# A change to a kernel

A Trainium2 kernel in raw Bass. Each change is traced through the code before it is run; then its result is given, and at the end why.

## The inputs

From the reference program:

~~~python
kernel_name = 'mk_adaln_d1_jaxref_r8_2bd802'
~~~

The reference program's inputs, by name, type and shape:

~~~text
L0_attn_x: float32 [8, 512, 128]
L0_attn_Wqkv: float32 [384, 128]
L0_attn_bqkv: float32 [384]
L0_attn_Wout: float32 [128, 128]
L0_attn_bout: float32 [128]
L0_attn_gamma: float32 [128]
L0_attn_beta: float32 [128]
L0_ffn_ln1_w: float32 [128]
L0_ffn_ln1_b: float32 [128]
L0_ffn_w_qkv: float32 [128, 384]
L0_ffn_w_proj: float32 [128, 128]
L0_ffn_ln2_w: float32 [128]
L0_ffn_ln2_b: float32 [128]
L0_ffn_gate_w: float32 [128, 8]
L0_ffn_gate_b: float32 [8]
L0_ffn_w1: float32 [8, 128, 512]
L0_ffn_w2: float32 [8, 512, 128]
L0_c: float32 [8, 128]
L0_wmod: float32 [128, 768]
~~~

## The kernel

This version passes the check below. Parts that the changes do not touch are left out, as marked.

~~~python
import concourse.bass as bass
from concourse import mybir
from contextlib import ExitStack
F32 = mybir.dt.float32
BF16 = mybir.dt.bfloat16
I32 = mybir.dt.int32
U32 = mybir.dt.uint32
ALU = mybir.AluOpType
ACT = mybir.ActivationFunctionType
AX = mybir.AxisListType.X
P = 128
B = 8
L = 512
D = 128
H = 16
E = D // H
C = L // P
T = B * C
NE = 8
# ... lines 20 to 25 left out
S = H // 2
# ... lines 27 to 49 left out
def adaln_kernel(nc, x, wqkv, bqkv, wout, bout, gamma, beta, ln1_w, ln1_b, w_qkv, w_proj,
# ... lines 51 to 58 left out
    with top:
        def sb(name, shape, dt=F32, ctx=top):
            return ctx.enter_context(nc.sbuf_tensor(name, shape, dt))
# ... lines 62 to 64 left out
        k.x_all = sb("x_all", [P, T * D])
        k.v_all = sb("v_all", [P, T * D])
        k.fq_all = sb("fq_all", [P, B * L])
        k.h_all = sb("h_all", [P, T * D])
# ... lines 69 to 92 left out
        k.halfneg = sb("halfneg", [P, C])
# ... lines 94 to 108 left out
def setup_phase(nc, k):
    with ExitStack() as ctx:
        def sb(name, shape, dt=F32):
            return ctx.enter_context(nc.sbuf_tensor(name, shape, dt))
        def sem(name):
            return ctx.enter_context(nc.semaphore(name))
# ... lines 115 to 159 left out
        with nc.Block() as block:
            @block.sync
            def _(sp):
# ... lines 163 to 165 left out
                for i in range(4):
                    sp.dma_start(k.tiles(k.x_all[:], T)[:, i * C * 2:(i + 1) * C * 2, :],
# ... lines 168 to 176 left out
            def _(pool):
                pool.memset(k.halfneg[:], -0.5)
# ... lines 179 to 187 left out
            def _(act):
                act.wait_ge(s_c, 48)
                act.activation(c_exp[:], c_raw[:], ACT.Exp, scale=-1.0).then_inc(s_e, 1)
                act.wait_ge(s_v, 1)
                for half in range(2):
                    ones = k.ks[0][64 * half + 32:64 * half + 64, half]
                    act.activation(ones, ones, ACT.Copy, bias=1.0)
                act.wait_ge(s_m, 2)
                act.activation(mrow[:, 2, :], k.bank[3][0:B, 2 * D:3 * D], ACT.Copy, bias=1.0).then_inc(s_mr, 1)
# ... lines 197 to 213 left out
            def _(dve):
# ... lines 215 to 227 left out
                done(dve.tensor_tensor(c_silu[:], c_raw[:], c_rec[:], ALU.mult))
# ... lines 229 to 246 left out
                done(dve.tensor_scalar(sgn[:], gates, 0.0, 2.0, ALU.is_ge, ALU.mult))
# ... lines 248 to 250 left out
                done(dve.tensor_tensor(mag[:], gates, sgn[:], ALU.mult))
# ... lines 252 to 254 left out
                dve.tensor_tensor(mrow[:, 4, :], mag[:, 1], sgn[:, 1], ALU.mult).then_inc(s_mr, 1)
                done(dve.tensor_tensor(mag[:, 0], mag[:, 0], sgn[:, 0], ALU.mult))
                after()
                dve.tensor_tensor(mrow[:, 0, :], mag[:, 0], gamma_r[:], ALU.mult).then_inc(s_mr, 1)
                dve.tensor_tensor(mrow[:, 1, :], mag[:, 0], beta_r[:], ALU.mult).then_inc(s_mr, 1)
# ... lines 260 to 274 left out
def late_loads(nc, sp, k, sem):
# ... lines 276 to 291 left out
    with nc.allow_non_contiguous_dma("columns of gains and shifts"):
# ... lines 293 to 300 left out
    body(0, True, False)
    with eng.Fori(1, B // 2 - 1) as it:
        body(it, False, False)
    body(B // 2 - 1, False, True)
U4 = 4
def part(parts, u, z, i):
    return parts[:, (6 * u + 3 * z + i) * L:(6 * u + 3 * z + i + 1) * L]
def store_parts(sp, k, parts, it, u, s_p3, s_ps):
    sp.wait_ge(s_p3, it * 2 * U4 + 2 * u + 4)
    sp.dma_start(k.parts_dram[bass.ds(it * U4 + u, 1)].rearrange("b z p l -> p (b z) l"),
                 k.tiles(parts[:, u * 6 * L:(u + 1) * 6 * L], 6)).then_inc(s_ps[u], 16)
STACK_LOADS = [(side, half, i) for i in range(3) for side in range(2) for half in range(2)]
N_STACK = len(STACK_LOADS) * 16
def load_stack(sp, k, u, b, side, half, i):
    rows, first = 3 - i, (0, 3, 5)[i]
    r = 64 * half + E * first
    dst = (k.ks[u][r:r + E * rows, half] if side else k.qs[u][r:r + E * rows]).rearrange("p s l -> p (s l)")
    src = k.parts_dram[bass.ds(b, 1)].rearrange("b (z i) (h e s) l -> z i h (b e) (s l)", z=2, h=2, e=E)[side]
    src = src[0:rows, half] if side else src[i:i + 1, half].to_broadcast([rows, E, S * L])
    sp.dma_start(dst, src).then_inc(k.s_stk[u], 16)
def norm_stats(dve, k, st, mv, ve, src, s_st, s_mv, s_ve, rounds):
    N = U4 * C
    dve.memset(k.spare[:, 0:1], 0.0)
    for u in range(U4 + 2):
        if u < U4:
            for i in range(u * C, u * C + C):
                dve.bn_stats(st[:, i, :], src(i)).then_inc(s_st, 1)
        if 1 <= u <= U4:
            dve.wait_ge(s_st, rounds * N + u * C)
            dve.memset(k.spare[:, u:u + 1], 0.0)
            for i in range((u - 1) * C, u * C):
                dve.bn_aggr(mv[:, i, :], st[:, i, :]).then_inc(s_mv, 1)
        if u >= 2:
# ... lines 334 to 342 stand in the diff
        def sb(name, shape, dt=F32):
            return ctx.enter_context(nc.sbuf_tensor(name, shape, dt))
        def sem(name):
            return ctx.enter_context(nc.semaphore(name))
        st = sb("a_st", [P, N, 6])
# ... lines 348 to 353 stand in the diff
        rl = sb("a_rl", [P, 2, L])
        parts = sb("a_parts", [P, U4 * 6 * L], BF16)
        r1 = sb("a_r1", [P, 2, L])
        fk = sb("a_fk", [P, U4, L])
        s_st, s_mv, s_ve, s_rs = sem("a_stats"), sem("a_means"), sem("a_variances"), sem("a_rstd")
        s_xn, s_tr, s_ht = sem("a_normed"), sem("a_transposed"), sem("a_h_ready")
# ... lines 360 to 365 stand in the diff
            @block.sync
            def _(sp):
                late = late_loads(nc, sp, k, s_late)
                for u in range(U4):
                    sp.sem_inc(s_ps[u], 16)
                with sp.Fori(0, B // U4) as it:
                    for u in range(U4):
                        store_parts(sp, k, parts, it, u, s_p3, s_ps)
                for b in range(2):
                    sp.wait_ge(s_ps[b], 32)
                    for load in STACK_LOADS:
                        load_stack(sp, k, b, b, *load)
                for u in range(U4):
                    sp.wait_ge(s_ps[u], 16 * (B // U4) + 16)
                sp.wait_ge(s_late, 16 * late)
            @block.vector
            def _(dve):
# ... lines 383 to 396 stand in the diff
                            dve.wait_ge(s_pj, it * 2 * U4 + n + 1)
                            dve.wait_ge(s_ex, it * 2 * U4 + n + 1)
                            dve.tensor_scalar(rl[:, z, :], k.bank[4 + 2 * (u % 2) + z][:], k.bq2[:, 2 + z:3 + z],
                                              FEAT_EPS, ALU.add, ALU.max).then_inc(s_rl, 1)
                        for z in range(2):
                            n = 2 * u + z
                            dve.wait_ge(s_rl, it * 2 * U4 + n + 1)
                            if z == 0:
                                f = k.fq_all[:, bass.ds(it * (U4 * L) + u * L, L)]
                            else:
                                f = fk[:, u, :]
                                if u == 0:
                                    dve.wait_ge(s_kt, it * U4 + 1)
                            dve.scalar_tensor_tensor(f, ex[:, z, :], 1.0, rl[:, z, :],
                                                     ALU.min, ALU.add).then_inc(s_ph, 1)
                        for z in range(2):
                            n = 2 * u + z
                            dve.wait_ge(s_ph, it * 2 * U4 + n + 1)
                            dve.wait_ge(s_p1, it * 2 * U4 + n + 1)
                            f = k.fq_all[:, bass.ds(it * (U4 * L) + u * L, L)] if z == 0 else fk[:, u, :]
                            dve.wait_ge(s_p3, it * 2 * U4 + n + 1)
                            dve.tensor_tensor(r1[:, z, :], f,
                                              part(parts, u, z, 0),
                                              ALU.subtract).then_inc(s_r1, 1)
                    features(0)
                    features(1)
                    for u in range(U4):
                        dve.wait_ge(s_v, it * U4 + u + 1)
                        dve.tensor_tensor(k.tiles(k.v_all[:, bass.ds(it * (N * D) + u * C * D, C * D)], C),
                                          k.tiles(k.bank[u][:], C), k.rep(k.BV, C), ALU.add).then_inc(s_vc, 1)
                    features(2)
                    features(3)
            @block.gpsimd
            def _(pool):
                pool.sem_inc(s_p3, 2)
                with pool.Fori(0, B // U4) as it:
                    for u in range(U4):
                        rstd(pool, k, rs, ve, u, s_ve, s_rs, it)
                    for n in range(2 * U4):
                        u, z = n // 2, n % 2
                        pool.wait_ge(s_p2, it * 2 * U4 + n + 1)
                        pool.tensor_tensor(part(parts, u, z, 2),
                                           r1[:, z, :],
                                           part(parts, u, z, 1),
                                           ALU.subtract).then_inc(s_p3, 1)
# ... lines 442 to 449 stand in the diff
                    def features(u):
                        for z in range(2):
                            act.wait_ge(s_pj, it * 2 * U4 + 2 * u + z + 1)
                            act.activation(ex[:, z, :], k.bank[4 + 2 * (u % 2) + z][:], ACT.Exp,
                                           bias=k.bq2[:, z:z + 1]).then_inc(s_ex, 1)
                        for z in range(2):
                            n = 2 * u + z
                            f = k.fq_all[:, bass.ds(it * (U4 * L) + u * L, L)] if z == 0 else fk[:, u, :]
                            act.wait_ge(s_ph, it * 2 * U4 + n + 1)
                            if z == 0:
                                act.wait_ge(s_ps[u], it * 16 + 16)
                            act.activation(part(parts, u, z, 0),
                                           f, ACT.Copy).then_inc(s_p1, 1)
                        for z in range(2):
                            n = 2 * u + z
                            act.wait_ge(s_r1, it * 2 * U4 + n + 1)
                            act.activation(part(parts, u, z, 1),
                                           r1[:, z, :], ACT.Copy).then_inc(s_p2, 1)
                    for u in range(U4):
                        features(u)
                    for u in range(U4):
                        act.wait_ge(s_kt, it * U4 + u + 2)
                        act.activation(k.h_all[:, bass.ds(it * (N * D) + u * C * D, C * D)], k.bank[u][:],
# ... lines 473 to 479 stand in the diff
                        for c in range(C):
                            i = u * C + c
                            pe.wait_ge(s_xn, it * N + i + 1)
                            pe.transpose(k.bank[u][:, c * P:(c + 1) * P], xn[:, i * D:(i + 1) * D],
                                         k.ident).then_inc(s_tr, 1)
                    def qk(u):
                        pe.wait_ge(s_ht, it * U4 + u + 1)
                        if u >= 2:
                            pe.wait_ge(s_rl, it * 2 * U4 + 2 * (u - 1))
                        for z in range(2):
                            pe.matmul(k.bank[4 + 2 * (u % 2) + z][:], k.wlt[:, z * D:(z + 1) * D],
                                      ht[:, u * L:(u + 1) * L], start=True, stop=True).then_inc(s_pj, 1)
                    qk(0)
                    qk(1)
                    for u in range(U4):
                        pe.wait_ge(s_ht, it * U4 + u + 1)
                        for c in range(C):
                            last = pe.matmul(k.bank[u][:, c * P:(c + 1) * P],
                                             ht[:, u * L + c * P:u * L + (c + 1) * P],
                                             k.wlt[:, 2 * D:3 * D], start=True, stop=True)
                        last.then_inc(s_v, 1)
                    qk(2)
                    qk(3)
                    for u in range(U4):
                        pe.wait_ge(s_vc, it * U4 + u + 1)
                        pe.wait_ge(s_ph, it * 2 * U4 + 2 * u + 2)
                        for c in range(C):
                            last = pe.transpose(k.bank[u][:, c * P:(c + 1) * P], fk[:, u, c * P:(c + 1) * P], k.ident)
                        last.then_inc(s_kt, 1)
                    pe.wait_ge(s_kc, it * U4 + U4)
R4 = 4
def linear_attend(nc, k):
    with ExitStack() as ctx:
        def sb(name, shape, dt=F32):
            return ctx.enter_context(nc.sbuf_tensor(name, shape, dt))
        def sem(name):
            return ctx.enter_context(nc.semaphore(name))
# ... lines 517 to 528 left out
        s_nm, s_nt, s_tr, s_de = sem("b_numerators"), sem("b_numerators_out"), sem("b_turned"), sem("b_denominators")
# ... lines 530 to 537 left out
        with nc.Block() as block:
            @block.sync
            def _(sp):
                for u in range(2):
                    sp.dma_start(kt[u][:], k.h_all[:, u * C * D:(u + 1) * C * D]).then_inc(s_ktl[u], 16)
                with sp.Fori(1, B // 2) as it:
                    for u in range(2):
                        sp.wait_ge(s_nm, it * (2 * NU) + (u - 1) * NU)
                        sp.dma_start(kt[u][:], k.h_all[:, bass.ds(it * (2 * C * D) + u * C * D, C * D)]).then_inc(s_ktl[u], 16)
# ... lines 547 to 549 left out
            def _(pe):
# ... lines 551 to 570 left out
                def numerators(b, u, n):
                    c, g = n // G, n % G
                    cols = slice(g * P, (g + 1) * P)
                    if g == 0:
                        wait(pe, s_nt, b * C + c - 1)
                    if c:
                        if g == 0:
                            wait(pe, s_sp, b * (C - 1) + c)
                        pe.matmul(b_nm[c % 2][:, cols], spad[u][:, c - 1, cols],
                                  k.fq_all[:, bass.ds(b * L + c * P, P)], start=True, stop=False,
                                  skip_group_check=True)
                    wait(pe, s_am, b * NU + n + 1)
                    for j in range(GH):
                        last = pe.matmul(b_nm[c % 2][VW * j:VW * j + E + 1, cols], vp[u][:, c, GH * g + j, :],
# ... lines 585 to 587 left out
                def turn(q, c):
# ... lines 589 to 592 left out
                    last.then_inc(s_tr, 1)
# ... lines 594 to 636 left out
            def _(dve):
                def masked(b, n):
                    wait(dve, s_at, b * NU + n + 1)
                    wait(dve, s_nm, b * NU + n - R4 + 1)
                    dve.tensor_tensor(am[:, n % R4, :, :], k.tiles(b_at[n % 2][:], GH), k.rep(k.causal, GH),
                                      ALU.mult).then_inc(s_am, 1)
                def state(b, u, c):
                    wait(dve, s_sm, b * (C - 1) + c + 1)
                    dve.tensor_tensor(spad[u][:, c, :].rearrange("p (h w) -> p h w", h=H)[:, :, 0:E + 1],
                                      b_state[:, 0:H * (E + 1)].rearrange("p (h w) -> p h w", h=H),
                                      k.hmask.unsqueeze(2).to_broadcast([P, H, E + 1]),
                                      ALU.mult).then_inc(s_sp, 1)
                def normalise(q, c):
                    wait(dve, s_tr, q + 1)
                    heads = b_tr[:].rearrange("p (h w) -> p h w", h=H)
                    dve.tensor_scalar(den[:, c % 2, :], heads[:, :, E], EPS, None, ALU.add).then_inc(s_de, 1)
                    wait(dve, s_de, q + 1)
                    dve.reciprocal(den[:, c % 2, :], den[:, c % 2, :]).then_inc(s_rc, 1)
                    wait(dve, s_rc, q + 1)
                    dve.tensor_tensor(on[:, c % 2, :].rearrange("p (h e) -> p h e", h=H), heads[:, :, 0:E],
                                      den[:, c % 2, :].unsqueeze(2).to_broadcast([P, H, E]),
                                      ALU.mult).then_inc(s_on, 1)
                def output(b):
                    wait(dve, s_y, b * C + C)
                    dve.tensor_tensor(k.tiles(k.v_all[:, bass.ds(b * (C * D), C * D)], C), k.tiles(b_y[:], C),
                                      k.rep(k.BO, C), ALU.add).then_inc(s_yc, 1)
                def body(it, first, last):
                    for u in range(2):
                        b = it * 2 + u
                        first_b, last_b = first and u == 0, last and u == 1
                        for n in range(NU):
                            c, g = n // G, n % G
                            masked(b, n)
                            if g == 0 and not (first_b and c < 2):
                                normalise(b * C + c - 2, (c - 2) % C)
# ... lines 672 to 683 left out
                for c in (C - 2, C - 1):
                    normalise((B - 1) * C + c, c)
                output(B - 1)
            @block.scalar
            def _(act):
                def values(b, u):
                    wait(act, s_nm, (b - 1) * NU)
                    act.activation(vp[u][:, :, :, 0:E], k.v_all[:, bass.ds(b * (C * D), C * D)]
                                   .rearrange("p (c h e) -> p c h e", c=C, h=H), ACT.Copy).then_inc(s_vp, 1)
                def numerators_out(q, c):
                    wait(act, s_nm, (q + 1) * G)
                    wait(act, s_tr, q - 1)
                    act.activation(nt[:, c % 2, :], b_nm[c % 2][:], ACT.Copy).then_inc(s_nt, 1)
                def output_out(q, c):
                    wait(act, s_oT, q + 1)
                    act.activation(ot[:, c % 2, :], b_ot[:, 0:P], ACT.Copy).then_inc(s_oc, 1)
                def body(it, first, last):
                    for u in range(2):
                        b = it * 2 + u
                        for c in range(C):
                            q = b * C + c
                            if c == 0 and not (last and u == 1):
                                values(b + 1, 1 - u)
                            numerators_out(q, c)
                            if not (first and u == 0 and c == 0):
                                output_out(q - 1, (c - 1) % C)
                values(0, 0)
                paired(act, body)
                output_out(B * C - 1, C - 1)
def softmax_prepare(nc, k):
    N = U4 * C
    with ExitStack() as ctx:
        def sb(name, shape, dt=F32):
            return ctx.enter_context(nc.sbuf_tensor(name, shape, dt))
        def sem(name):
            return ctx.enter_context(nc.semaphore(name))
        st = sb("c_st", [P, N, 6])
# ... lines 721 to 726 stand in the diff
        r1 = sb("c_r1", [P, 2, L])
        parts = sb("c_parts", [P, U4 * 6 * L], BF16)
        s_st, s_mv, s_ve, s_rs = sem("c_stats"), sem("c_means"), sem("c_variances"), sem("c_rstd")
        s_z, s_t1, s_ln, s_xn = sem("c_x_shifted"), sem("c_scaled"), sem("c_layernorms"), sem("c_normed")
# ... lines 731 to 736 stand in the diff
            def _(sp):
                for u in range(U4):
                    sp.sem_inc(s_ps[u], 16)
                with sp.Fori(0, B // U4) as it:
                    for u in range(U4):
                        store_parts(sp, k, parts, it, u, s_p3, s_ps)
                for b in range(1):
                    sp.wait_ge(s_ps[b], 32)
                    for load in STACK_LOADS:
                        load_stack(sp, k, b, b, *load)
                for u in range(U4):
                    sp.wait_ge(s_ps[u], 16 * (B // U4) + 16)
            def tile_at(a, it, i):
                return a[:, bass.ds(it * (N * D) + i * D, D)]
            @block.vector
            def _(dve):
                with dve.Fori(0, B // U4) as it:
                    for m, (src, dst, gain) in enumerate(((k.v_all, k.x_all, k.G_OF), (k.x_all, k.h_all, k.CB_OF))):
                        norm_stats(dve, k, st, mv[:, m], ve, lambda i: tile_at(src, it, i),
                                   s_st, s_mv, s_ve, it * 3 + m)
                        for i in range(N):
                            row = k.mod4[:, bass.ds(it * (U4 * D) + gain + (i // C) * D, D)]
                            dve.scalar_tensor_tensor(tmp[:, i * D:(i + 1) * D], tile_at(src, it, i), mv[:, m, i, 0:1],
                                                     row, ALU.subtract, ALU.mult).then_inc(s_t1, 1)
                        for i in range(N):
                            if i % C == 0:
                                dve.wait_ge(s_rs, (it * 3 + m) * U4 + i // C + 1)
                                dve.wait_ge(s_t1, (it * 2 + m) * N + i + C)
                                if m == 0:
                                    dve.wait_ge(s_z, it * U4 + i // C + 1)
                            shift = (tile_at(k.x_all, it, i) if m == 0 else
                                     k.mod4[:, bass.ds(it * (U4 * D) + k.SB_OF + (i // C) * D, D)])
                            dve.scalar_tensor_tensor(tile_at(dst, it, i), tmp[:, i * D:(i + 1) * D], rs[:, m, i:i + 1],
                                                     shift, ALU.mult, ALU.add).then_inc(s_ln, 1)
# ... lines 771 to 781 stand in the diff
                            dve.wait_ge(s_p1, it * 2 * U4 + n + 1)
                            dve.wait_ge(s_p3, it * 2 * U4 + n + 1)
                            dve.tensor_tensor(r1[:, z, :], k.bank[4 + 2 * (u % 2) + z][:],
                                              part(parts, u, z, 0),
                                              ALU.subtract).then_inc(s_r1, 1)
            @block.gpsimd
            def _(pool):
                pool.sem_inc(s_p3, 2)
                with pool.Fori(0, B // U4) as it:
                    for u in range(U4):
                        xu = k.tiles(k.x_all[:, bass.ds(it * (N * D) + u * C * D, C * D)], C)
                        pool.tensor_tensor(xu, xu, k.mod4[:, bass.ds(it * (U4 * D) + k.B_OF + u * D, D)]
                                           .unsqueeze(1).to_broadcast([P, C, D]), ALU.add).then_inc(s_z, 1)
                        rstd(pool, k, rs[:, 0], ve, u, s_ve, s_rs, it * 3)
                    for m in range(1, 3):
                        for u in range(U4):
                            rstd(pool, k, rs[:, m], ve, u, s_ve, s_rs, it * 3 + m)
                    for n in range(2 * U4):
                        u, z = n // 2, n % 2
                        pool.wait_ge(s_p2, it * 2 * U4 + n + 1)
                        pool.tensor_tensor(part(parts, u, z, 2),
                                           r1[:, z, :],
                                           part(parts, u, z, 1),
                                           ALU.subtract).then_inc(s_p3, 1)
            @block.scalar
# ... lines 807 to 813 stand in the diff
                    for u in range(U4):
                        for z in range(2):
                            act.wait_ge(s_pj, it * 2 * U4 + 2 * u + z + 1)
                            if z == 0:
                                act.wait_ge(s_ps[u], it * 16 + 16)
                            act.activation(part(parts, u, z, 0),
                                           k.bank[4 + 2 * (u % 2) + z][:], ACT.Copy).then_inc(s_p1, 1)
                        for z in range(2):
                            act.wait_ge(s_r1, it * 2 * U4 + 2 * u + z + 1)
                            act.activation(part(parts, u, z, 1),
                                           r1[:, z, :], ACT.Copy).then_inc(s_p2, 1)
                        act.wait_ge(s_v, it * U4 + u + 1)
                        act.activation(k.v_all[:, bass.ds(it * (N * D) + u * C * D, C * D)], k.bank[u][:],
                                       ACT.Copy).then_inc(s_vc, 1)
            @block.tensor
            def _(pe):
                with pe.Fori(0, B // U4) as it:
                    for u in range(U4):
                        if u == 0:
                            pe.wait_ge(s_vc, it * U4 + 1)
                        pe.wait_ge(s_xn, it * N + (u + 1) * C)
                        for c in range(C):
                            i = u * C + c
                            last = pe.transpose(k.bank[u][:, c * P:(c + 1) * P], xn[:, i * D:(i + 1) * D], k.ident)
                        last.then_inc(s_tr, 1)
                    for u in range(U4):
                        pe.wait_ge(s_ht, it * U4 + u + 1)
                        if u >= 2:
                            pe.wait_ge(s_r1, it * 2 * U4 + 2 * (u - 1))
                        for z in range(2):
                            pe.matmul(k.bank[4 + 2 * (u % 2) + z][:], k.wsm[:, z * D:(z + 1) * D],
                                      ht[:, u * L:(u + 1) * L], start=True, stop=True).then_inc(s_pj, 1)
                        for c in range(C):
# ... lines 847 to 849 left out
def softmax_attend(nc, k):
    with ExitStack() as ctx:
        def sb(name, shape, dt=F32):
            return ctx.enter_context(nc.sbuf_tensor(name, shape, dt))
        def sem(name):
            return ctx.enter_context(nc.semaphore(name))
# ... lines 856 to 874 left out
        with nc.Block() as block:
# ... lines 876 to 900 left out
            def _(pool):
                def body(it, first, last):
                    for u in range(2):
                        b = it * 2 + u
                        wait(pool, s_pv, (b - 1) * (G * C))
                        for c in range(C):
                            pool.tensor_copy(vp[u][:, c, :, 0:E],
                                             k.v_all[:, bass.ds(b * (C * D) + c * D, D)].rearrange("p (h e) -> p h e", h=H)
# ... lines 909 to 999 left out
            def _(dve):
# ... lines 1001 to 1005 left out
                def normalise(i, n):
                    c, f = i % G, n - G
                    heads = b_misc[:].rearrange("p (h w) -> p h w", h=H)
                    wait(dve, s_ft, f + 1)
                    dve.reciprocal(den[:, c % 2, :], heads[:, :, E]).then_inc(s_fr, 1)
                    wait(dve, s_fr, f + 1)
                    dve.tensor_tensor(on[:, c % 2, :].rearrange("p (h e) -> p h e", h=H), heads[:, :, 0:E],
                                      den[:, c % 2, :].unsqueeze(2).to_broadcast([P, H, E]), ALU.mult).then_inc(s_fo, 1)
                def add(i, n):
                    f = n - G
                    wait(dve, s_fp, f + 1)
                    y = k.h_all[:, bass.ds(f * D, D)]
                    dve.tensor_tensor(y, y, b_misc[:, 0:P], ALU.add).then_inc(s_fh, 1)
                def body(it, first, last):
                    for i in range(NG):
# ... lines 1021 to 1023 left out
                        for kt in range(C):
# ... lines 1025 to 1029 left out
                            if kt == 2 and behind:
                                normalise(i, n)
# ... lines 1032 to 1040 left out
                for c in range(C):
                    normalise(c, B * G + c)
                    add(c, B * G + c)
            @block.scalar
            def _(act):
                def probs(i, n, kt, x):
# ... lines 1047 to 1049 left out
                    act.activation(pt[:, kt % 2, x, :], b_s[x][:], ACT.Exp, scale=SCALE).then_inc(s_e, 1)
                def maxima_out(i, n):
                    wait(act, s_mt, n + 1)
                    wait(act, s_row[i % 2], (n - i % 2) * 16)
                    act.activation(mt[:, i % 2, :], b_misc[0:4 * C, 0:P], ACT.Copy, scale=-1.0).then_inc(s_mc, 1)
# ... lines 1055 to 1064 left out
                            probs(i, n, kt, 0)
                            if kt == 1 and not (last and i + 1 >= NG):
                                maxima_out(i + 1, n + 1)
                            if kt == 3 and not (first and i < G):
                                output_out(i, n)
                            probs(i, n, kt, 1)
                            if kt == 0 and not (first and i == 0):
                                numerators_out(i - 1, n - 1)
                maxima_out(0, 0)
                paired(act, body)
                numerators_out(NG - 1, B * G - 1)
                for c in range(C):
                    output_out(c, B * G + c)
def route_phase(nc, k):
    with ExitStack() as ctx:
        def sb(name, shape, dt=F32):
            return ctx.enter_context(nc.sbuf_tensor(name, shape, dt))
        k.token_u = sb("e_token_u", [P, MT], U32)
        k.expert_i = sb("e_expert_i", [P, MT], I32)
        k.w1_all = sb("e_w1", [P, NE * HID])
        k.w2_all = sb("e_w2", [P, NE * HID])
        k.s_w = ctx.enter_context(nc.semaphore("e_weights_in"))
        gate(nc, k)
        sort_tokens(nc, k)
        run_experts(nc, k)
        add_experts(nc, k)
def gate(nc, k):
    N = U4 * C
    with ExitStack() as ctx:
        def sb(name, shape, dt=F32):
            return ctx.enter_context(nc.sbuf_tensor(name, shape, dt))
        def sem(name):
            return ctx.enter_context(nc.semaphore(name))
# ... lines 1098 to 1108 stand in the diff
            @block.sync
            def _(sp):
                for u in range(U4):
                    sp.sem_inc(s_cp[u], 16)
                with sp.Fori(0, B // U4) as it:
                    for u in range(U4):
                        sp.wait_ge(s_xn, it * N + (u + 1) * C)
                        sp.dma_start(k.xn_dram[bass.ds((it * N + u * C) * P, C * P), :].rearrange("(c p) d -> p c d", p=P),
                                     k.tiles(xn[:, u * C * D:(u + 1) * C * D], C)).then_inc(s_cp[u], 16)
                for e in range(NE):
                    sp.dma_start(k.w1_all[:, e * HID:(e + 1) * HID], k.w1[e]).then_inc(k.s_w, 16)
                    sp.dma_start(k.w2_all[:, e * HID:(e + 1) * HID].rearrange("p (c d) -> p c d", c=HC),
                                 k.w2[e].rearrange("(c p) d -> p c d", p=P)).then_inc(k.s_w, 16)
                for u in range(U4):
                    sp.wait_ge(s_cp[u], 16 * (B // U4) + 16)
            @block.vector
            def _(dve):
# ... lines 1126 to 1153 stand in the diff
                        for c in range(C):
                            i = u * C + c
                            last = pe.transpose(k.bank[u][:, c * P:(c + 1) * P], xn[:, i * D:(i + 1) * D], k.ident)
                        last.then_inc(s_tr, 1)
                    turn(0)
                    for u in range(U4):
                        if u + 1 < U4:
                            turn(u + 1)
                        pe.wait_ge(s_ht, it * U4 + u + 1)
                        for c in range(C):
                            pe.matmul(k.bank[4][:, bass.ds((it * N + u * C + c) * NE, NE)],
                                             ht[:, u * L + c * P:u * L + (c + 1) * P], k.gatew[:],
                                             start=True, stop=True)
def sort_tokens(nc, k):
    with ExitStack() as ctx:
        def sb(name, shape, dt=F32):
            return ctx.enter_context(nc.sbuf_tensor(name, shape, dt))
        def sem(name):
            return ctx.enter_context(nc.semaphore(name))
        logits = sb("f_logits", [P, T, NE])
        mx = sb("f_mx", [P, T])
        eq = sb("f_eq", [P, T, NE])
        oh = sb("f_onehot", [P, T, NE])
        tot = sb("f_tot", [P, T * NE])
        cum = [sb(f"f_cum{i}", [P, T * NE]) for i in range(2)]
        over = sb("f_over", [P, NE, T])
        used = sb("f_used", [P, NE])
        ends = [sb(f"f_ends{i}", [P, NE]) for i in range(2)]
        base = sb("f_base", [P, NE])
        row = sb("f_row", [P, T, NE])
        place = sb("f_place", [P, T])
        past = sb("f_past", [P, MT, NE])
# ... lines 1186 to 1205 left out
        with nc.Block() as block:
            @block.vector
            def _(dve):
# ... lines 1209 to 1230 left out
                done(dve.tensor_tensor(eq[:], eq[:], k.rep(FIRST, T), ALU.mult))
# ... lines 1232 to 1245 left out
                done(dve.tensor_tensor(base[:], end, used[:], ALU.subtract))
                after()
                done(dve.tensor_scalar(base[:], base[:], float(P), None, ALU.mult))
                done(dve.tensor_tensor(flat(row[:]), k.bank[0][:, 0:T * NE], tot[:], ALU.subtract))
# ... lines 1250 to 1252 left out
                done(dve.tensor_tensor(row[:], row[:], k.rep(base[:], T), ALU.add))
                after()
                done(dve.tensor_tensor(row[:], row[:], oh[:], ALU.mult))
# ... lines 1256 to 1261 left out
                done(dve.tensor_tensor(inside[:], begun[:, :, 0:MT], begun[:, :, 1:MT + 1], ALU.subtract))
                after()
                done(dve.tensor_scalar(tile_of[:], tile_of[:], -float(P), float(P), ALU.mult, ALU.add))
                done(dve.tensor_scalar(ids[:, :, 0, :], inside[:], ROW, None, ALU.mult))
                done(dve.tensor_tensor(ids[:, :, 1, :], inside[:], across(LEFT, MT), ALU.mult))
# ... lines 1267 to 1279 left out
                done(dve.tensor_scalar(token[:], k.bank[2][:, MT:2 * MT], -float(P), float(T * P), ALU.mult, ALU.add))
# ... lines 1281 to 1286 left out
            def _(pool):
                for b in range(B):
                    cols = slice(b * C * D, (b + 1) * C * D)
                    pool.tensor_tensor(k.tiles(k.v_all[:, cols], C), k.tiles(k.h_all[:, cols], C),
                                       k.rep(k.gb_all[:, b * D:(b + 1) * D], C), ALU.mult).then_inc(s_gy, 1)
                    pool.wait_ge(s_gy, b + 1)
                    pool.tensor_tensor(k.x_all[:, cols], k.x_all[:, cols], k.v_all[:, cols], ALU.add).then_inc(s_xy, 1)
# ... lines 1294 to 1306 left out
def run_experts(nc, k):
    with ExitStack() as ctx:
        def sb(name, shape, dt=F32):
            return ctx.enter_context(nc.sbuf_tensor(name, shape, dt))
        def sem(name):
            return ctx.enter_context(nc.semaphore(name))
# ... lines 1313 to 1335 left out
        def expert_of(eng, j):
            return eng.value_load(k.expert_i[0:1, bass.ds(j, 1)], min_val=0, max_val=NE - 1)
        with nc.Block() as block:
            @block.gpsimd
            def _(pool):
                def tokens(j):
                    return bass.IndirectOffsetOnAxis(ap=k.token_u[:, j:j + 1], axis=0)
# ... lines 1343 to 1359 left out
            def _(pe):
# ... lines 1361 to 1371 left out
                def down(j, u):
# ... lines 1373 to 1375 left out
                    for c in range(HC):
                        last = pe.matmul(b_dn[u][:, 0:D], hid[u][:, c * P:(c + 1) * P],
                                         k.w2_all[:, bass.ds(e * HID + c * D, D)], start=(c == 0), stop=(c == HC - 1))
# ... lines 1379 to 1390 left out
            def _(dve):
# ... lines 1392 to 1395 left out
                def body(it, j, u, first, last):
                    e = expert_of(dve, j)
                    wait(dve, s_up, j - R3 + 1)
                    dve.tensor_copy(w1c[u][:], k.w1_all[:, bass.ds(e * HID, HID)]).then_inc(s_w1, 1)
                    wait(dve, s_t, j + 1)
                    dve.tensor_scalar(xt[u][:], b_t[:, 0:P], k.lnw[:, 2:3], k.lnw[:, 3:4], ALU.mult, ALU.add
# ... lines 1402 to 1416 left out
def add_experts(nc, k):
    with ExitStack() as ctx:
        def sem(name):
            return ctx.enter_context(nc.semaphore(name))
# ... lines 1421 to 1425 left out
        def add(eng, who):
            done = 0
            for b in range(B):
                if BY[b] == who:
                    done += 1
                    cols = slice(b * C * D, (b + 1) * C * D)
                    m = k.tiles(k.v_all[:, cols], C)
                    eng.wait_ge(s_in[b], 16)
                    eng.tensor_tensor(m, m, k.rep(k.gb_all[:, b * D:(b + 1) * D], C), ALU.mult).then_inc(s_m[who], 1)
                    eng.wait_ge(s_m[who], done)
                    eng.tensor_tensor(m, m, k.tiles(k.x_all[:, cols], C), ALU.add).then_inc(s_o[who], 1)
# ... lines 1437 to 1491 left out
~~~

## The check

Each version is built for the chip and then run in the instruction-level simulator with its race detector on. The run must end, and the outputs must be finite and agree with the reference within bounds. A version can fail by a data race, a semaphore race, a deadlock, NaN or inf, wrong values, a read of memory that it has not written, or a refusal by the build. The simulator fills memory that was never written with NaN and refuses most reads of bytes that still belong to an earlier tile.

## Change 1, to the kernel above

~~~diff
--- before.py
+++ after.py
@@ -334,9 +334,14 @@
             dve.wait_ge(s_mv, rounds * N + (u - 1) * C)
             dve.tensor_scalar(ve[:, (u - 2) * C:(u - 1) * C], mv[:, (u - 2) * C:(u - 1) * C, 1], LN_EPS, None,
                               ALU.add).then_inc(s_ve, 1)
-def rstd(pool, k, rs, ve, u, s_ve, s_rs, rounds):
+def rstd(pool, k, rs, ve, u, s_ve, s_rs, rounds, base=0):
     pool.wait_ge(s_ve, rounds * U4 + u + 1)
-    pool.tensor_tensor(rs[:, u * C:(u + 1) * C], ve[:, u * C:(u + 1) * C], k.halfneg[:], ALU.pow).then_inc(s_rs, 1)
+    pool.tensor_tensor(rs[:, bass.ds(base + u * C, C)], ve[:, u * C:(u + 1) * C], k.halfneg[:], ALU.pow).then_inc(s_rs, 1)
+def shifts(dve, nb, mv, rs, s_rs, s_nb, rounds, base=0):
+    for u in range(U4):
+        cols = bass.ds(base + u * C, C)
+        dve.wait_ge(s_rs, rounds * U4 + u + 1)
+        dve.scalar_tensor_tensor(nb[:, cols], mv[:, u * C:(u + 1) * C, 0], -1.0, rs[:, cols], ALU.mult, ALU.mult).then_inc(s_nb, 1)
 def linear_prepare(nc, k):
     N = U4 * C
     with ExitStack() as ctx:
@@ -348,6 +353,7 @@
         mv = sb("a_mv", [P, N, 2])
         ve = sb("a_ve", [P, N])
         rs = sb("a_rs", [P, N])
+        nb = sb("a_nb", [P, N])
         xn = sb("a_xn", [P, N * D])
         ht = sb("a_ht", [P, U4 * L])
         ex = sb("a_ex", [P, 2, L])
@@ -360,6 +366,7 @@
         s_pj, s_ex, s_rl, s_ph = sem("a_projected"), sem("a_exp"), sem("a_relu"), sem("a_features")
         s_p1, s_r1, s_p2, s_p3 = sem("a_part1"), sem("a_rest1"), sem("a_part2"), sem("a_part3")
         s_v, s_vc, s_kt, s_kc = sem("a_v"), sem("a_v_copied"), sem("a_k_transposed"), sem("a_k_copied")
+        s_nb = sem("a_shifts")
         s_ps = [sem(f"a_parts_stored{u}") for u in range(U4)]
         s_late = sem("a_late_loads")
         with nc.Block() as block:
@@ -383,14 +390,7 @@
                 with dve.Fori(0, B // U4) as it:
                     norm_stats(dve, k, st, mv, ve, lambda i: k.x_all[:, bass.ds(it * (N * D) + i * D, D)],
                                s_st, s_mv, s_ve, it)
-                    for i in range(N):
-                        if i % C == 0:
-                            dve.wait_ge(s_rs, it * U4 + i // C + 1)
-                        if i == 0:
-                            dve.wait_ge(s_tr, it * N + 1)
-                        dve.tensor_scalar(xn[:, i * D:(i + 1) * D],
-                                          k.x_all[:, bass.ds(it * (N * D) + i * D, D)],
-                                          mv[:, i, 0:1], rs[:, i:i + 1], ALU.subtract, ALU.mult).then_inc(s_xn, 1)
+                    shifts(dve, nb, mv, rs, s_rs, s_nb, it)
                     def features(u):
                         for z in range(2):
                             n = 2 * u + z
@@ -442,8 +442,16 @@
             @block.scalar
             def _(act):
                 with act.Fori(0, B // U4) as it:
-                    for u in range(U4):
-                        act.wait_ge(s_tr, it * N + C * (u + 1) + 1)
+                    def normalise(u):
+                        act.wait_ge(s_nb, it * U4 + u + 1)
+                        for i in range(u * C, (u + 1) * C):
+                            act.activation(xn[:, i * D:(i + 1) * D], k.x_all[:, bass.ds(it * (N * D) + i * D, D)],
+                                           ACT.Identity, bias=nb[:, i:i + 1], scale=rs[:, i:i + 1]).then_inc(s_xn, 1)
+                    normalise(0)
+                    for u in range(U4):
+                        if u + 1 < U4:
+                            normalise(u + 1)
+                        act.wait_ge(s_tr, it * N + C * (u + 1))
                         act.activation(ht[:, u * L:(u + 1) * L], k.bank[u][:], ACT.Identity,
                                        bias=k.sat[:, bass.ds(it * U4 + u, 1)],
                                        scale=k.ca1t[:, bass.ds(it * U4 + u, 1)]).then_inc(s_ht, 1)
@@ -473,7 +481,6 @@
                                        ACT.Copy).then_inc(s_kc, 1)
             @block.tensor
             def _(pe):
-                pe.sem_inc(s_tr, 1)
                 pe.sem_inc(s_kt, 1)
                 with pe.Fori(0, B // U4) as it:
                     for u in range(U4):
@@ -721,6 +728,7 @@
         mv = sb("c_mv", [P, 3, N, 2])
         ve = sb("c_ve", [P, N])
         rs = sb("c_rs", [P, 3, N])
+        nb = sb("c_nb", [P, N])
         xn = sb("c_xn", [P, N * D])
         tmp = sb("c_tmp", [P, N * D])
         ht = sb("c_ht", [P, U4 * L])
@@ -731,6 +739,7 @@
         s_tr, s_ht, s_pj = sem("c_transposed"), sem("c_h_ready"), sem("c_projected")
         s_p1, s_r1, s_p2, s_p3 = sem("c_part1"), sem("c_rest1"), sem("c_part2"), sem("c_part3")
         s_v, s_vc = sem("c_v"), sem("c_v_copied")
+        s_nb = sem("c_shifts")
         s_ps = [sem(f"c_parts_stored{u}") for u in range(U4)]
         with nc.Block() as block:
             @block.sync
@@ -771,11 +780,7 @@
                         dve.wait_ge(s_ln, it * (2 * N) + (m + 1) * N)
                     norm_stats(dve, k, st, mv[:, 2], ve, lambda i: tile_at(k.h_all, it, i),
                                s_st, s_mv, s_ve, it * 3 + 2)
-                    for i in range(N):
-                        if i % C == 0:
-                            dve.wait_ge(s_rs, (it * 3 + 2) * U4 + i // C + 1)
-                        dve.tensor_scalar(xn[:, i * D:(i + 1) * D], tile_at(k.h_all, it, i),
-                                          mv[:, 2, i, 0:1], rs[:, 2, i:i + 1], ALU.subtract, ALU.mult).then_inc(s_xn, 1)
+                    shifts(dve, nb, mv[:, 2], rs[:, 2], s_rs, s_nb, it * 3 + 2)
                     for u in range(U4):
                         for z in range(2):
                             n = 2 * u + z
@@ -807,7 +812,15 @@
             def _(act):
                 act.sem_inc(s_vc, 1)
                 with act.Fori(0, B // U4) as it:
-                    for u in range(U4):
+                    def normalise(u):
+                        act.wait_ge(s_nb, it * U4 + u + 1)
+                        for i in range(u * C, (u + 1) * C):
+                            act.activation(xn[:, i * D:(i + 1) * D], tile_at(k.h_all, it, i),
+                                           ACT.Identity, bias=nb[:, i:i + 1], scale=rs[:, 2, i:i + 1]).then_inc(s_xn, 1)
+                    normalise(0)
+                    for u in range(U4):
+                        if u + 1 < U4:
+                            normalise(u + 1)
                         act.wait_ge(s_tr, it * U4 + u + 1)
                         act.activation(ht[:, u * L:(u + 1) * L], k.bank[u][:], ACT.Identity,
                                        bias=k.lnw[:, 1:2], scale=k.lnw[:, 0:1]).then_inc(s_ht, 1)
@@ -1098,11 +1111,12 @@
         st = sb("e_st", [P, N, 6])
         mv = sb("e_mv", [P, N, 2])
         ve = sb("e_ve", [P, N])
-        rs = sb("e_rs", [P, N])
+        rs = sb("e_rs", [P, T])
+        nb = sb("e_nb", [P, T])
         xn = sb("e_xn", [P, N * D])
         ht = sb("e_ht", [P, U4 * L])
         s_st, s_mv, s_ve, s_rs = sem("e_stats"), sem("e_means"), sem("e_variances"), sem("e_rstd")
-        s_xn = sem("e_normed")
+        s_nb, s_xn = sem("e_shifts"), sem("e_normed")
         s_cp = [sem(f"e_normed_stored{u}") for u in range(U4)]
         s_tr, s_ht = sem("e_transposed"), sem("e_transposed_out")
         with nc.Block() as block:
@@ -1126,28 +1140,31 @@
                 with dve.Fori(0, B // U4) as it:
                     norm_stats(dve, k, st, mv, ve, lambda i: k.h_all[:, bass.ds(it * (N * D) + i * D, D)],
                                s_st, s_mv, s_ve, it)
-                    dve.wait_ge(s_tr, it * U4 + 1)
-                    for i in range(N):
-                        if i % C == 0:
-                            dve.wait_ge(s_rs, it * U4 + i // C + 1)
-                            dve.wait_ge(s_cp[i // C], it * 16 + 16)
-                        dve.tensor_scalar(xn[:, i * D:(i + 1) * D], k.h_all[:, bass.ds(it * (N * D) + i * D, D)],
-                                          mv[:, i, 0:1], rs[:, i:i + 1], ALU.subtract, ALU.mult).then_inc(s_xn, 1)
+                    shifts(dve, nb, mv, rs, s_rs, s_nb, it, it * N)
             @block.gpsimd
             def _(pool):
                 with pool.Fori(0, B // U4) as it:
                     for u in range(U4):
-                        rstd(pool, k, rs, ve, u, s_ve, s_rs, it)
+                        rstd(pool, k, rs, ve, u, s_ve, s_rs, it, it * N)
             @block.scalar
             def _(act):
                 with act.Fori(0, B // U4) as it:
-                    for u in range(U4):
-                        act.wait_ge(s_tr, it * U4 + u + 2)
+                    def normalise(u):
+                        act.wait_ge(s_nb, it * U4 + u + 1)
+                        act.wait_ge(s_cp[u], it * 16 + 16)
+                        for i in range(u * C, (u + 1) * C):
+                            act.activation(xn[:, i * D:(i + 1) * D], k.h_all[:, bass.ds(it * (N * D) + i * D, D)],
+                                           ACT.Identity, bias=nb[:, bass.ds(it * N + i, 1)],
+                                           scale=rs[:, bass.ds(it * N + i, 1)]).then_inc(s_xn, 1)
+                    normalise(0)
+                    for u in range(U4):
+                        if u + 1 < U4:
+                            normalise(u + 1)
+                        act.wait_ge(s_tr, it * U4 + u + 1)
                         act.activation(ht[:, u * L:(u + 1) * L], k.bank[u][:], ACT.Identity,
                                        bias=k.lnw[:, 3:4], scale=k.lnw[:, 2:3]).then_inc(s_ht, 1)
             @block.tensor
             def _(pe):
-                pe.sem_inc(s_tr, 1)
                 with pe.Fori(0, B // U4) as it:
                     def turn(u):
                         pe.wait_ge(s_xn, it * N + (u + 1) * C)
~~~

### Trace

1. The hunks, in order.
   - `rstd` gains `base` and writes `rs[:, bass.ds(base + u * C, C)]`. `shifts` is new: the vector engine writes `nb` from `mv` and `rs`, waits `s_rs`, increments `s_nb`.
   - linear_prepare: `a_nb` [128,16] and `s_nb`. The vector loop that wrote `xn`, with waits on `s_rs` and `s_tr`, becomes `shifts`. The scalar engine gets `normalise(u)`, writing `xn` and incrementing `s_xn`. Its `s_tr` wait drops by one, and `pe.sem_inc(s_tr, 1)` goes.
   - softmax_prepare: `c_nb`, `s_nb`, `shifts` on `mv[:, 2]` and `rs[:, 2]`, and `normalise` on the scalar engine from `k.h_all`.
   - gate: `e_rs` and `e_nb` are T=128 columns wide, indexed by `it * N`. The vector waits on `s_tr` and `s_cp` go, the `s_cp` wait moves to `normalise`, and the seed on `s_tr` goes.

2. Arithmetic. `nb = (mean * -1.0) * rs`, then Identity gives `rs * x + nb = (x - mean) * rs`. This is the old result with different rounding. `mv[:, u*C:(u+1)*C, 0]`, `nb[:, cols]` and `rs[:, cols]` are all [128,4]. For `mv[:, 2]` the view is [P,N,2], as `norm_stats` already takes it. Values agree.

3. Operand legality. The activation takes `bias` and `scale` as [P,1] fp32 SBUF operands, which the Trainium skill's ScalarE page allows. Register offsets on both already occur in `bias=k.sat[:, bass.ds(it * U4 + u, 1)]`. The vector instruction has two SBUF inputs, both full-height fp32 tensors starting at partition 0, so the quadrant hazard does not arise. Pool keeps `ALU.pow` and SBUF operands; only the offset became a slice. With base 0, `bass.ds(4, 4)` is a plain integer slice, as when `bass.ds(b * L + c * P, P)` is built with integer `b`. Legal on the printed lines.

4. Linear, first trip. The last `norm_stats` step (u=5) waits `s_mv` at 16, so all of `mv` is complete. It has raised `s_ve` to 4. Pool writes rs 0..3 after `s_ve` 1 and raises `s_rs` to 1. Vector waits `s_rs` 1, writes nb 0..3 and raises `s_nb` to 1. Scalar waits `s_nb` 1, then reads rs and nb. Is its read of rs ordered after pool, when it waits only on `s_nb`? The vector instruction that raises `s_nb` started after `s_rs` was met, so the chain pool, vector, scalar closes it. `k.x_all` is not written in the printed lines of this block.

5. Linear, counts. Scalar runs normalise(0) and normalise(1), `s_xn` = 8, then waits `s_tr` >= 4. PE increments `s_tr` on each transpose, so four transposes of bank 0 give 4. With u=3 the wait is 16; trip 1 starts at 16+4=20. The removed seed matches the removed `+ 1`. The only other printed `s_tr` wait in this block was the vector's `it * N + 1`, also removed.

6. Linear, reuse in trip 1. Could normalise(0) overwrite `xn` while trip 0 transposes read it? Scalar waited for `s_tr` >= 16 in trip 0, so all those reads are done. Could pool overwrite `rs`, or vector overwrite `nb`, while scalar still reads them? PE waits `s_xn` up to 16 before its qk matmuls, which raise `s_pj`. Vector waits `s_pj` inside `features`, before trip 1's `norm_stats` raises `s_ve` to 5 for pool. So every normalise read has completed before either writer, closed by `dve.wait_ge(s_pj, it * 2 * U4 + n + 1)`.

7. Linear, banks and deadlock. Trip 1's transposes write bank 0..3 after `pe.wait_ge(s_kc, it * U4 + U4)`, so scalar has finished reading the K transposes. `ht` in trip 1 is written after `s_tr` 20, from a PE transpose issued after the matmuls that read `ht`; matmuls complete in program order. Scalar's trip 1 normalise(0) waits `s_nb` 5, which needs vector to end trip 0. That needs `s_p3` from pool, which needs `s_p2`; scalar has already issued all of those. No cycle.

8. Softmax, first trip. `shifts` has rounds `it * 3 + 2`, so its `s_rs` waits are 9..12; pool's third group raises exactly those. Scalar waits `s_nb` 1..4, then reads `h_all`. The `h_all` writes are finished because vector waited `s_ln` at `(m + 1) * N` = 32 before `norm_stats`. PE waits `s_xn` 4, 8, 12, 16, and one `s_tr` per u meets scalar's 1..4.

9. Softmax, trip 1. `xn` reuse: scalar has waited `s_tr` 4. `rs[:, 2]` and `nb` reuse: vector waits `s_p1`, which scalar raises after `s_pj`, which PE raises only after `s_xn` 16. Pool's new rs[:, 2] comes after the later `s_ve`. Bank 0 is held by `pe.wait_ge(s_vc, it * U4 + 1)`: with the seed of 1, trip 1's 5 needs all four copies. The writes of `v_all` come after vector's read in the same trip, through `s_nb`, `s_xn`, PE and `s_v`. Progress is as in step 7.

10. Gate. Here vector no longer waits on PE or scalar, so it may run trip 1 while scalar is in trip 0. Which buffers does it overwrite? `rs` and `nb` go to columns 16..31, against 0..15, inside 128, so they are disjoint. `ve` is written again in trip 1: vector's `shifts` waited `s_rs` 4, so pool's four reads are complete. `mv` and `st` are read by vector alone; the last `s_rs` wait does not cover the shifts' own reads of `mv`. Does trip 1's `bn_aggr` overtake them? VectorE's queue is strict FIFO by the Trainium skill's PSUM page, and between lie four `bn_stats` and the wait `s_st` 20. The wait `s_st` 20 closes it: it proves `bn_stats` of trip 1, which come after the shifts' reads in that queue.

11. Gate, `xn` reuse. Readers are PE and the stores. Trip 0 ended scalar's loop with `s_tr` >= 4, so all transposes are done. The store of u is covered by `act.wait_ge(s_cp[u], it * 16 + 16)`: 16 from the seed, 32 in trip 1 after the first store's full increment. Each `s_cp[u]` has one store in flight at a time, since store 2 waits for trip 1's `s_xn`. No partial count meets it.

12. Gate, PE. It runs turn(0), turn(1), then waits `s_ht` 1. Scalar runs normalise 0 and 1, waits `s_tr` 1, writes ht 0, normalises 2, waits 2. turn(2) needs `s_xn` 12, raised by normalise(2), which follows ht 0 and waits only `s_nb` and `s_cp`. No cycle. Trip 1's turn(u) writes bank u after PE waited `s_ht` 4 in trip 0. `ht` is rewritten after `s_tr` 5, whose transpose follows the trip 0 matmuls.

13. Space and semaphores: 64 to 192 bytes per partition per phase and one scoped semaphore. The total cannot be formed because lines are left out; growth is small.

14. Nothing found closes as a fault. The riskiest new access is scalar's read of `rs` and `nb` across trips in linear_prepare, held by the vector's `s_pj` wait; in gate the T-wide columns hold it. The forecast is that the version passes. What remains open is a rule of the builder or detector on unseen lines.

Verdict before the run: it passes the check (chance of passing: 88 in 100).

### Result

The version passed the check.

## Why change 1 passed

A near version failed with a data race:

~~~text
RaceCondition: Single-core race (core 0)
WRITE(e_rs) without proper synchronization with prior op READ(e_rs) which is Activation instruction #606, but this WRITE is only synchronized with Activation instructions through #605.
Prior Instruction I-10375 : ACT Activation out=[dt.float32@e_xn_set:[[2048, 128], [1, 128]]] in=[dt.float32@h_all_set:R[Activation_tmp_10373][[4096, 128], [1, 128]], dt.float32@e_nb_set:[[16, 128], [1, 1]], dt.float32@e_rs_set:[[16, 128], [1, 1]], 0] func=ActivationFunctionType.Identity  update:S[e_normed]++1
[cut]
~~~

From that version to this one:

~~~diff
--- before.py
+++ after.py
@@ -335,12 +335,12 @@
             dve.tensor_scalar(ve[:, (u - 2) * C:(u - 1) * C], mv[:, (u - 2) * C:(u - 1) * C, 1], LN_EPS, None,
                               ALU.add).then_inc(s_ve, 1)
-def rstd(pool, k, rs, ve, u, s_ve, s_rs, rounds):
+def rstd(pool, k, rs, ve, u, s_ve, s_rs, rounds, base=0):
     pool.wait_ge(s_ve, rounds * U4 + u + 1)
-    pool.tensor_tensor(rs[:, u * C:(u + 1) * C], ve[:, u * C:(u + 1) * C], k.halfneg[:], ALU.pow).then_inc(s_rs, 1)
-def shifts(dve, nb, mv, rs, s_rs, s_nb, rounds):
+    pool.tensor_tensor(rs[:, bass.ds(base + u * C, C)], ve[:, u * C:(u + 1) * C], k.halfneg[:], ALU.pow).then_inc(s_rs, 1)
+def shifts(dve, nb, mv, rs, s_rs, s_nb, rounds, base=0):
     for u in range(U4):
-        cols = slice(u * C, (u + 1) * C)
+        cols = bass.ds(base + u * C, C)
         dve.wait_ge(s_rs, rounds * U4 + u + 1)
-        dve.scalar_tensor_tensor(nb[:, cols], mv[:, cols, 0], -1.0, rs[:, cols], ALU.mult, ALU.mult).then_inc(s_nb, 1)
+        dve.scalar_tensor_tensor(nb[:, cols], mv[:, u * C:(u + 1) * C, 0], -1.0, rs[:, cols], ALU.mult, ALU.mult).then_inc(s_nb, 1)
 def linear_prepare(nc, k):
     N = U4 * C
@@ -1112,6 +1112,6 @@
         mv = sb("e_mv", [P, N, 2])
         ve = sb("e_ve", [P, N])
-        rs = sb("e_rs", [P, N])
-        nb = sb("e_nb", [P, N])
+        rs = sb("e_rs", [P, T])
+        nb = sb("e_nb", [P, T])
         xn = sb("e_xn", [P, N * D])
         ht = sb("e_ht", [P, U4 * L])
@@ -1141,10 +1141,10 @@
                     norm_stats(dve, k, st, mv, ve, lambda i: k.h_all[:, bass.ds(it * (N * D) + i * D, D)],
                                s_st, s_mv, s_ve, it)
-                    shifts(dve, nb, mv, rs, s_rs, s_nb, it)
+                    shifts(dve, nb, mv, rs, s_rs, s_nb, it, it * N)
             @block.gpsimd
             def _(pool):
                 with pool.Fori(0, B // U4) as it:
                     for u in range(U4):
-                        rstd(pool, k, rs, ve, u, s_ve, s_rs, it)
+                        rstd(pool, k, rs, ve, u, s_ve, s_rs, it, it * N)
             @block.scalar
             def _(act):
@@ -1155,5 +1155,6 @@
                         for i in range(u * C, (u + 1) * C):
                             act.activation(xn[:, i * D:(i + 1) * D], k.h_all[:, bass.ds(it * (N * D) + i * D, D)],
-                                           ACT.Identity, bias=nb[:, i:i + 1], scale=rs[:, i:i + 1]).then_inc(s_xn, 1)
+                                           ACT.Identity, bias=nb[:, bass.ds(it * N + i, 1)],
+                                           scale=rs[:, bass.ds(it * N + i, 1)]).then_inc(s_xn, 1)
                     normalise(0)
                     for u in range(U4):
~~~

The place most easily broken is `gate`. After the change its vector and Pool streams wait on nothing that the scalar engine raises: the old `dve.wait_ge(s_tr, it * U4 + 1)` and the `s_cp` waits have left the vector, while `normalise` reads `rs` and `nb` on the scalar engine. Trip 1's `rstd` can therefore run while trip 0's `normalise` still reads.

With `rs` and `nb` at [P, N], trip 1 rewrites columns 0 to 15. The near version's message names that pair: WRITE(e_rs) against Activation #606, which reads `e_rs`, with synchronization only through #605.

In this version `rs = sb("e_rs", [P, T])`, `it * N` as `base`, and the scalar's `bass.ds(it * N + i, 1)` give trip 0 columns 0 to 15 and trip 1 columns 16 to 31. T = B * C = 32, so the two trips never share bytes. `nb` gets the same treatment, though the message reports the race on `e_rs` alone and shows `e_nb` only as another operand of the prior Activation.

Linear and softmax can reuse the same columns in every trip because their vector waits `s_pj` or `s_p1`, which follow the scalar's reads through `s_xn` and PE. The deciding rule, in the code and the message, is that a cross-engine overwrite in an SBUF buffer needs an order, or disjoint bytes. Behaviour on a chip was not run.

The trace in hindsight. Step 10 decided it: gate's vector may run ahead, and the per-trip columns keep the accesses apart. False numbers:
- Step 1, "T=128 columns wide", and step 10, "inside 128": T = B * C = 8 * 4 = 32, so columns 16 to 31 end exactly at the limit.
- Step 10, "four `bn_stats`": eight precede the wait for `s_st` 20, at u = 0 and u = 1.

Step 9's chain through `s_v` in softmax rested partly on left-out PE lines, and step 13 could form no total because allocations are left out. The pass settles for the simulator the doubts about `bass.ds` operands and detector rules that steps 3 and 14 touched.

To carry over. When reads of a small per-trip buffer move to another engine and the old waits leave the producer, check whether any wait still leads from those reads to the next trip's writes. If none does, check that the trips use disjoint columns and that the buffer is wide enough for the last one.
